# A change to a kernel

A Trainium2 kernel in raw Bass. Each change is traced through the code before it is run; then its result is given, and at the end why.

## The inputs

The reference program's inputs, by name, type and shape:

~~~text
x: float32 [128, 64, 128]
ctx_1024: float32 [128, 64, 128]
mask_BxS2_if0: int32 [128, 64]
mask_1x1xSxS2_if1: int32 [1, 1, 64, 64]
L0_attn_Wq: float32 [128, 128]
L0_attn_bq: float32 [128]
L0_attn_Wk: float32 [128, 128]
L0_attn_bk: float32 [128]
L0_attn_Wv: float32 [128, 128]
L0_attn_bv: float32 [128]
L0_attn_dist_emb: float32 [255, 8]
L0_attn_Wo: float32 [128, 128]
L0_attn_bo: float32 [128]
L0_attn_ln_gamma: float32 [128]
L0_attn_ln_beta: float32 [128]
L0_xattn_Wk: float32 [128, 128]
L0_xattn_bk: float32 [128]
L0_xattn_Wv: float32 [128, 128]
L0_xattn_bv: float32 [128]
L0_xattn_Wq: float32 [128, 128]
L0_xattn_bq: float32 [128]
L0_xattn_Woff: float32 [80, 128]
L0_xattn_boff: float32 [80]
L0_xattn_Wo: float32 [128, 128]
L0_xattn_bo: float32 [128]
L0_ffn_w1: float32 [8, 128, 64]
L0_ffn_b1: float32 [8, 64]
L0_ffn_w2: float32 [8, 64, 128]
L0_ffn_b2: float32 [8, 128]
L0_ffn_centroids: float32 [8, 128]
L0_ffn_w_route: float32 [8, 128]
L1_attn_Wq: float32 [256, 128]
L1_attn_Wkv_down: float32 [64, 128]
L1_attn_Wk_up: float32 [256, 64]
L1_attn_Wv_up: float32 [256, 64]
L1_attn_Wo: float32 [128, 256]
L1_xattn_Wq: float32 [128, 128]
L1_xattn_bq: float32 [128]
L1_xattn_Wk: float32 [128, 128]
L1_xattn_bk: float32 [128]
L1_xattn_Wv: float32 [128, 128]
L1_xattn_bv: float32 [128]
L1_xattn_Wo: float32 [128, 128]
L1_xattn_bo: float32 [128]
L1_ffn_gate_W: float32 [128, 8]
L1_ffn_gate_b: float32 [8]
L1_ffn_expert_W: float32 [8, 128, 128]
L1_ffn_expert_b: float32 [8, 128]
~~~

## The kernel

This version passes the check below. Parts that the changes do not touch are left out, as marked.

~~~python
from contextlib import ExitStack
import concourse.bass as bass
from concourse import mybir
F32 = mybir.dt.float32
F16 = mybir.dt.float16
BF16 = mybir.dt.bfloat16
I32 = mybir.dt.int32
ALU = mybir.AluOpType
ACT = mybir.ActivationFunctionType
AX = mybir.AxisListType.X
# ... lines 11 to 17 stand in the diff
NK = 5
HP = H16 // 2
NS = HP * NK * 2
LAT = 64
E = 8
# ... lines 23 to 25 left out
NEG = -1e9 * float(D8) ** 0.5
EPS_LN = 1e-5
QT = 4
M_SLOTS = 4
UNITS = 512
# ... lines 31 to 43 stand in the diff
    "f1_xT": 1, "f1_shifted": 1, "f1_exp": 1, "f1_p": 1, "f1_rank": 1,
})
# ... lines 46 to 48 left out
def psum_plan():
# ... lines 50 to 55 left out
                before = list(d)[len(d) - n] if len(d) >= n else None
                d[(name, g)] = (len(d) % n, len(d) // n, before)
# ... lines 58 to 65 stand in the diff
        f"{_l}_A": [("M", f"{_l}_xT")],
        f"{_l}_B": [("M", f"{_l}_qk"), ("M", f"{_l}_v")],
# ... lines 68 to 74 left out
STAGE_USES.update({
    "g0_A": [("M", "g0_xT")],
# ... lines 77 to 84 stand in the diff
    "f0_B": [("M", "f0_lg"), ("M", "f0_h")],
    "f0_C": [("M", "f0_gT")],
    "f0_D": [("M", "f0_gb")],
# ... lines 88 to 104 stand in the diff
    READ_BY[f"g0_s{_n}"] = ("g0_sampled", _n + 1)
def spread(ap, axis, n):
    u = ap.unsqueeze(axis)
    shape = list(u.shape)
    shape[axis] = n
    return u.broadcast_to(shape)
def decoder_kernel(nc, A, out):
    tok = lambda a: a.rearrange("b s d -> (b s) d").rearrange("(t p) d -> t p d", p=P)
    x_t, ctx_t, out_t = tok(A["x"]), tok(A["ctx"]), tok(out)
    rel = nc.dram_tensor("rel_scores", [B, S, H16, S], F32, kind="Internal").ap()
    rel_t = rel.rearrange("b l h r -> (b l) (h r)").rearrange("(t p) n -> t p n", p=P)
    with ExitStack() as ctx:
        def sb(name, shape, dt=F32, c=ctx):
            return c.enter_context(nc.sbuf_tensor(name, shape, dt))
        def sem(name):
            return ctx.enter_context(nc.semaphore(name))
        psS = ctx.enter_context(nc.psum_tensor("psS", [P, 2, 2 * UNITS], F32))
        psM = ctx.enter_context(nc.psum_tensor("psM", [P, M_SLOTS, UNITS], F32))
        loaded_weights = sem("loaded_weights")
        prepared = sem("prepared")
        x4_loaded = sem("x4_loaded")
        rel_stored = sem("rel_stored")
        tiles_loaded = sem("tiles_loaded")
        out_stored = sem("out_stored")
        sig = {n: sem(n) for n in SIGNALS}
# ... lines 130 to 135 stand in the diff
        for name, a in A.items():
            if name in ("x", "ctx") or name.startswith("rel_") or name.startswith("bc_"):
                continue
            W[name] = sb("w_" + name, list(a.shape), a.dtype)
        for name, a in A.items():
            if name.startswith("bc_"):
                W[name] = sb("w_" + name, [P, a.shape[-1]])
        c_normT = sb("c_normT", [P, 2 * E])
# ... lines 144 to 152 stand in the diff
        with ExitStack() as c0:
            cn = sb("cn", [E, P], c=c0)
# ... lines 155 to 159 left out
            m2 = sb("m2", [P, S], I32, c=c0)
            with nc.Block() as block:
# ... lines 162 to 179 left out
                def _(dve):
                    steps = [0]
                    def link(ins):
                        steps[0] += 1
                        ins.then_inc(dve_step, 1)
                        dve.wait_ge(dve_step, steps[0])
# ... lines 186 to 194 stand in the diff
                    for p in range(2):
                        dve.tensor_scalar(lsel[:, p, :], W["seq_of_tile"][:, p * TILES:(p + 1) * TILES], lrow[:, 1:2],
                                          None, ALU.mult).then_inc(prepared, 1)
                    link(dve.tensor_tensor(cn2[:, :], W["centroids"][:, :], W["centroids"][:, :], ALU.mult))
                    dve.tensor_reduce(css[:, 0:1], cn2[:, :], AX, ALU.add).then_inc(prepared, 1)
# ... lines 200 to 225 left out
        with ExitStack() as c1:
# ... lines 227 to 259 left out
            with ExitStack() as c2:
# ... lines 261 to 268 left out
                with nc.Fori(0, HP // 2) as it:
                    with nc.Block() as block:
# ... lines 271 to 319 left out
                        def _(sp):
                            for j in range(2):
                                for c in range(NCH // 2):
                                    sp.wait_ge(q_free, j * NCH + 2 * c + 2)
# ... lines 324 to 327 left out
        plan = psum_plan()
        def gs(name, shape, dt=F32):
# ... lines 330 to 378 stand in the diff
            if isinstance(who, tuple):
                after(pe, who[0], g, who[1])
            else:
                after(pe, who, g)
        def fullM(eng, name, g):
            s, n, _ = plan["M"][(name, g)]
            eng.wait_ge(m_full[s], n + 1)
            return psM[:, s, :]
        def takeM(pe, name, g):
            s, _, before = plan["M"][(name, g)]
            if before:
                await_reader(pe, before)
            return psM[:, s, :], m_full[s]
# ... lines 392 to 406 left out
        with nc.Block() as block:
# ... lines 408 to 424 left out
                    pool.memset(table[g][:], 0.0).then_inc(pool_step, 1)
            @block.sync
# ... lines 427 to 433 stand in the diff
            with nc.Block() as block:
# ... lines 435 to 443 stand in the diff
                        sp.dma_start(out_t[bass.ds(it * G + g, 1)].rearrange("o p d -> (o p) d"), x_out[g][:, :]).then_inc(
                            out_stored, 16)
                @block.tensor
                def _(pe):
                    def transpose_x(l, g):
# ... lines 449 to 455 stand in the diff
                            mm = pe.transpose(ps[:, P:2 * P], c_in[g][:, :], ident[:, :])
                        mm.then_inc(full, 1)
# ... lines 458 to 532 left out
                    def sample_inputs(g):
# ... lines 534 to 539 left out
                        for b in range(2):
                            for e in range(2):
                                for p in range(2):
                                    mm = pe.matmul(dst[S * p:S * p + S, b, e, :, :], cT[g][:, b * S + e:(b + 1) * S + e],
                                                   W["g0_wkv"][:, p * P:(p + 1) * P], start=True, stop=True)
                        mm.then_inc(full, 1)
                    def offsets(g):
                        after(pe, "g0_qT", g)
                        ps, full = takeM(pe, "g0_off", g)
                        pe.matmul(ps[:, 0:NS], qk_sb[g][:, 0, :], W["g0_woff"][:, :], start=True, stop=True).then_inc(full, 1)
                    def transpose_idx(g):
                        after(pe, "g0_idx", g)
                        ps, full = takeM(pe, "g0_idxT", g)
# ... lines 553 to 572 stand in the diff
                                    for part in range(3):
# ... lines 574 to 580 stand in the diff
                        after(pe, "f0_xT", g)
                        ps, full = takeM(pe, "f0_lg", g)
                        pe.matmul(ps[:, 0:2 * E], xT[g][:, :], c_normT[:, :], start=True, stop=True).then_inc(full, 1)
                        ps, full = takeM(pe, "f0_h", g)
                        for c in range(4):
                            mm = pe.matmul(ps[:, c * P:(c + 1) * P], W["f0_w1"][:, c * P:(c + 1) * P], xT[g][:, :],
# ... lines 587 to 592 left out
                    def spread_gates(g):
                        after(pe, "f0_gatesT", g)
                        ps, full = takeM(pe, "f0_gb", g)
                        for c in range(4):
                            mm = pe.matmul(ps[:, c * P:(c + 1) * P], W["expert_rows"][:, c * P:(c + 1) * P],
                                           latT[g][0:E, :], start=True, stop=True)
                        mm.then_inc(full, 1)
                    def experts_out(g):
                        after(pe, "f0_gated", g)
                        ps, full = takeM(pe, "f0_o", g)
                        for c in range(4):
                            pe.matmul(ps[:, 0:D], hT[g][:, c * P:(c + 1) * P], W["f0_w2"][:, c * D:(c + 1) * D],
                                      start=(c == 0), stop=False)
                        pe.matmul(ps[:, 0:D], latT[g][0:E, :], W["f0_b2"][:, :], start=False, stop=True).then_inc(full, 1)
                    def experts1(g):
                        after(pe, "f1_xT", g)
                        ps, full = takeM(pe, "f1_gs", g)
                        pe.matmul(ps[:, 0:E], xT[g][:, :], W["f1_gw"][:, :], start=True, stop=True).then_inc(full, 1)
# ... lines 611 to 622 stand in the diff
                            if stage in run:
                                run[stage](g)
# ... lines 625 to 634 left out
                def _(act):
                    def copy_xT(l, g):
# ... lines 637 to 639 left out
                        if l == "a0":
                            ins = act.copy(cT[g][:, 0:P], ps[:, P:2 * P])
                            ins.then_inc(sig["a0_cT"], 1)
                            after(act, "a0_cT", g)
                    def copy_qk(l, g):
                        ps = fullM(act, f"{l}_qk", g)
                        if l == "a1":
# ... lines 647 to 654 stand in the diff
                        n = heads_of[l][0] * S
                        after(act, f"{l}_shifted", g)
                        act.activation(probs[g][:, 0:n], probs[g][:, 0:n], ACT.Exp,
                                       scale=R32 if l == "a1" else R8).then_inc(sig[f"{l}_probs"], 1)
# ... lines 659 to 664 stand in the diff
                        act.copy(attT[g][:, 0:n, :].rearrange("p c q -> p (c q)"), ps[:, 0:n * P]).then_inc(sig[f"{l}_ctxT"], 1)
                    def latent(g):
                        ps = fullM(act, "a1_lat", g)
                        act.copy(latT[g][:, :], ps[0:LAT, 0:P]).then_inc(sig["a1_latent"], 1)
                    def high_parts(g):
                        after(act, "g0_kv", g)
                        act.copy(kvc[g][:, 0, :], kv[g][:, :]).then_inc(sig["g0_hi"], 1)
                        after(act, "g0_rest", g)
                        act.copy(kvc[g][:, 1, :], kv[g][:, :]).then_inc(sig["g0_mid"], 1)
                    def hats(g):
                        after(act, "g0_dist", g)
                        act.activation(dist[g][:, :, :], dist[g][:, :, :], ACT.Abs).then_inc(sig["g0_hat"], 1)
# ... lines 677 to 690 stand in the diff
                    def sample_exp(g):
                        after(act, "g0_shifted", g)
                        act.activation(small[g][:, 1, :], small[g][:, 1, :], ACT.Exp, scale=0.5 * R8).then_inc(sig["g0_probs"], 1)
                    def logits(g):
                        ps = fullM(act, "f0_lg", g)
                        act.copy(small[g][:, 2, 0:2 * E], ps[:, 0:2 * E]).then_inc(sig["f0_logits"], 1)
                        ps = fullM(act, "f0_h", g)
                        for c in range(4):
                            act.activation(hT[g][:, c * P:(c + 1) * P], ps[:, c * P:(c + 1) * P], ACT.Gelu,
                                           bias=W["f0_b1"][:, c:c + 1]).then_inc(sig["f0_h"], 1)
                    def gate_exp(g):
                        after(act, "f0_shifted", g)
                        act.activation(small[g][:, 1, 0:E], small[g][:, 1, 0:E], ACT.Exp).then_inc(sig["f0_exp"], 1)
# ... lines 704 to 714 stand in the diff
                        if stage == "g0_G":
# ... lines 716 to 731 left out
                def _(dve):
                    steps = [0]
                    def link(ins):
                        steps[0] += 1
                        ins.then_inc(dve_step, 1)
                        dve.wait_ge(dve_step, steps[0])
                    def bc(name, n=D):
                        return W["bc_" + name][:, 0:n]
                    def values(l, g):
# ... lines 741 to 744 left out
                        for p in range(2):
                            r = slice(S * p, S * p + S)
                            src = ps[r, 0:2 * n * d].rearrange("p (b n d) -> p b n d", b=2, n=n)
                            if l == "a1":
                                ins = dve.tensor_copy(v[r, :, :, p, 0:d], src)
                            else:
                                bias = spread(W[f"bc_{l}_bv"][r, :].rearrange("p (n d) -> p n d", n=n), 1, 2)
                                ins = dve.tensor_tensor(v[r, :, :, p, 0:d], src, bias, ALU.add)
                            ins.then_inc(sig[f"{l}_v"], 1)
                    def shift(l, g):
                        heads = heads_of[l][0]
                        n = heads * S
                        ps = fullS(dve, f"{l}_scores", g)
                        pr = probs[g][:, 0:n]
# ... lines 759 to 783 stand in the diff
                        o = ps[:, 0:heads * (d + 1)].rearrange("p (h d) -> p h d", h=heads)
                        link(dve.reciprocal(rmax[g][:, 0:heads].unsqueeze(2), o[:, :, d:d + 1]))
                        dve.tensor_tensor(att[g][:, 0:heads * d].rearrange("p (h d) -> p h d", h=heads), o[:, :, 0:d],
                                          spread(rmax[g][:, 0:heads], 2, d), ALU.mult).then_inc(sig[f"{l}_ctx"], 1)
# ... lines 788 to 792 left out
                    def residual(l, g):
                        ps = fullM(dve, f"{l}_o", g)
                        add = x_of[l][g][:, :] if l in ("a1", "f0") else xb[g][:, :]
                        if l in ("a0", "g0", "a2"):
                            after(dve, f"{l}_xb", g)
                        dve.tensor_tensor(hbuf[g][:, :], ps[:, 0:D], add, ALU.add).then_inc(sig[f"{l}_added"], 1)
                        after(dve, f"{l}_added", g)
                        if l == "a0":
                            link(norm("a0i", g, hbuf[g][:, :], None))
                            link(dve.tensor_tensor(hbuf[g][:, :], hbuf[g][:, :], bc("a0_gamma"), ALU.mult))
                            link(dve.tensor_tensor(hbuf[g][:, :], hbuf[g][:, :], bc("a0_beta"), ALU.add))
                            link(dve.tensor_tensor(hbuf[g][:, :], hbuf[g][:, :], x_in[g][:, :], ALU.add))
                        norm(l, g, x_to[l][g][:, :], None).then_inc(sig[f"{l}_x"], 1)
                        after(dve, f"{l}_x", g)
# ... lines 807 to 813 left out
                    def split_parts(g):
# ... lines 815 to 818 left out
                        for p in range(2):
                            r = slice(S * p, S * p + S)
                            for part in range(3):
                                dve.tensor_copy(table[g][r, part, p, :], kvc[g][r, part, :]).then_inc(sig["g0_table"], 1)
                    def positions(g):
# ... lines 824 to 834 stand in the diff
                        for e in range(2):
# ... lines 836 to 896 left out
                    def mixture(g):
                        ps = fullM(dve, "f1_gs", g)
                        lg = small[g][:, 2, :]
# ... lines 900 to 903 left out
                        dve.tensor_scalar(small[g][:, 1, 0:E], lg[:, 0:E], lg[:, 8:9], None, ALU.subtract).then_inc(sig["f1_shifted"], 1)
                    def mixture_gates(g):
                        lg = small[g][:, 2, :]
                        after(dve, "f1_exp", g)
# ... lines 908 to 914 stand in the diff
                        link(dve.tensor_scalar(lg[:, 24:32], lg[:, 24:32], 2.0, None, ALU.is_lt))
                        link(dve.tensor_scalar(lg[:, 32:40], lg[:, 16:24], 0.1, None, ALU.max))
# ... lines 917 to 935 stand in the diff
                            for g in range(G):
                                sampled_attention(g)
# ... lines 938 to 944 stand in the diff
                        for g in range(G):
# ... lines 946 to 953 stand in the diff
                    def link(ins):
# ... lines 955 to 971 stand in the diff
                        pool.tensor_tensor(xb[g][:, :], x_of[l][g][:, :], W[f"bc_{l}_bo"][:, :], ALU.add).then_inc(sig[f"{l}_xb"], 1)
# ... lines 973 to 1006 left out
                        pool.tensor_tensor(idx[g][:, :, 40:80], i0, i0, ALU.mult).then_inc(sig["g0_idx"], 1)
                        link(pool.tensor_tensor(dist[g][:, 0, :], w[2], w[1], ALU.subtract))
                        pool.tensor_scalar(dist[g][:, 1, :], dist[g][:, 0, :], -1.0, None, ALU.add).then_inc(sig["g0_dist"], 1)
                    def ranks_of(g):
# ... lines 1011 to 1021 left out
                        pool.tensor_tensor(r3, r3, e3, ALU.add).then_inc(sig["f1_rank"], 1)
                    def norm_of_x(g):
                        after(pool, "f0_sq", g)
                        pool.tensor_tensor(rstd[g][:, 1:2], rstd[g][:, 0:1], mhalf[:, :], ALU.pow).then_inc(sig["f0_rnorm"], 1)
                    for stage in STAGES:
# ... lines 1027 to 1034 stand in the diff
                            elif stage == "g0_C":
                                sampling_index(g)
# ... lines 1037 to 1041 left out
                                ranks_of(g)
                    for g in range(G):
# ... lines 1044 to 1050 stand in the diff
    c = np.ascontiguousarray
    p = np.arange(P)
# ... lines 1053 to 1117 left out
    a["mask_ss"] = c(i["mask_1x1xSxS2_if1"].reshape(S, S))
# ... lines 1119 to 1126 stand in the diff
    a["head16"] = (p[:, None] // D8 == np.arange(H16)[None]).astype(f)
    a["within4"] = (p[:, None] // D8 % 4 == np.arange(4)[None]).astype(f)
# ... lines 1129 to 1144 left out
~~~

## The check

Each version is built for the chip and then run in the instruction-level simulator with its race detector on. The run must end, and the outputs must be finite and agree with the reference within bounds. A version can fail by a data race, a semaphore race, a deadlock, NaN or inf, wrong values, a read of memory that it has not written, or a refusal by the build. The simulator fills memory that was never written with NaN and refuses most reads of bytes that still belong to an earlier tile. The race detector takes semaphore waits and drains, with what follows from them, as order. Queue order serves between TensorE's matmuls and transposes, except in the row-tile case below; on another engine it does not order a compute instruction's write after an earlier compute instruction's read, whatever the distance. It also counts as data races, when nothing orders them, two engines on one PSUM bank and 32-partition quadrant, reads included; two matmuls from different row tiles of one tiling mode into one bank and quadrant; and two Pool instructions in which different Q7 cores both read or both write the same 16 partitions, the cores being counted from each operand's start partition. A wait on an engine's compute instruction covers its earlier compute instructions. Most reads of SBUF or PSUM bytes last written under another tensor's name are refused, padding included.

## Change 1, to the kernel above

~~~diff
--- before.py
+++ after.py
@@ -11,7 +11,7 @@
 B, S, D = 128, 64, 128
 P = 128
 TILES = B * S // P
-G = 2
+G = 4
 TURNS = TILES // G
 H16, D8 = 16, 8
 H8, D32 = 8, 32
@@ -31,13 +31,14 @@
 SIGNALS = {}
 for _l in ("a0", "a1", "a2"):
     SIGNALS.update({
-        f"{_l}_xT": 1, f"{_l}_qk": 2, f"{_l}_masked": 8, f"{_l}_v": 2, f"{_l}_shifted": 1, f"{_l}_probs": 1,
+        f"{_l}_xT": 1, f"{_l}_qk": 2 if _l == "a1" else 5, f"{_l}_masked": 8 if _l == "a1" else 4, f"{_l}_v": 2, f"{_l}_shifted": 1, f"{_l}_probs": 1,
         f"{_l}_probsT0": 1, f"{_l}_probsT1": 1, f"{_l}_ctx": 1, f"{_l}_ctxT": 1, f"{_l}_xb": 1, f"{_l}_added": 1,
     })
 SIGNALS.update({
     "a0_cT": 1, "a1_latent": 1, "a0_x": 1, "a1_x": 1, "a2_x": 1, "g0_x": 1, "f0_x": 1, "f1_x": 1,
     "g0_xT": 1, "g0_qT": 1, "g0_qtok": 1, "g0_pos": 1, "g0_kv": 1, "g0_hi": 1, "g0_rest": 1, "g0_mid": 1,
-    "g0_table": 6, "g0_dist": 1, "g0_idx": 2, "g0_idxT": 1, "g0_hat": 1, "g0_onehotA": 6, "g0_onehotV": 4, "g0_added": 1, "f0_added": 1, "a0_summed": 1, "a2_where": 1, "f1_scored": 1, "f1_mixed": 1, "g0_sampled": 8,
+    "g0_table": 6, "g0_dist": 1, "g0_idx": 2, "g0_idxT": 1, "g0_hat": 1, "g0_onehotA": 7, "g0_onehotV": 3, "g0_added": 1, "f0_added": 1, "a0_summed": 1, "a2_where": 1, "f1_scored": 1, "f1_mixed": 1,
+    "f1_gates": 1, "f1_gatesT": 1, "f1_biased": 1, "g0_sampled": 8,
     "g0_shifted": 1, "g0_probs": 1, "g0_ctx": 1, "g0_ctxT": 1, "g0_xb": 1,
     "f0_xT": 1, "f0_sq": 1, "f0_rnorm": 1, "f0_logits": 1, "f0_h": 4, "f0_shifted": 1, "f0_exp": 1,
     "f0_gates": 1, "f0_gatesT": 1, "f0_gated": 1,
@@ -58,8 +59,8 @@
     return plan
 def attention_stages(l):
     return [f"{l}_A", f"{l}_B", f"{l}_C", f"{l}_D", f"{l}_E", f"{l}_F", f"{l}_G"]
-STAGES = (attention_stages("a0") + [f"g0_{n}" for n in "ABCDEFGH"] + [f"f0_{n}" for n in "ABCDE"]
-          + ["a1_A", "a1_L"] + attention_stages("a1")[1:] + attention_stages("a2") + ["f1_A", "f1_B"])
+STAGES = (attention_stages("a0") + [f"g0_{n}" for n in ("A", "B", "C", "D", "E0", "F0", "E1", "F1", "G", "H")] + [f"f0_{n}" for n in "ABCDE"]
+          + ["a1_A", "a1_L"] + attention_stages("a1")[1:] + attention_stages("a2") + ["f1_A", "f1_B", "f1_C", "f1_D"])
 STAGE_USES = {}
 for _l in ("a0", "a1", "a2"):
     STAGE_USES.update({
@@ -77,8 +78,10 @@
     "g0_B": [("M", "g0_q"), ("M", "g0_kv")],
     "g0_C": [("M", "g0_off")],
     "g0_D": [("M", "g0_idxT")],
-    "g0_E": [("M", f"g0_eq{n}") for n in range(10)],
-    "g0_F": [("M", f"g0_s{n}") for n in range(HP)],
+    "g0_E0": [("M", f"g0_eq{n}") for n in range(5)],
+    "g0_F0": [("M", f"g0_s{n}") for n in range(HP // 2)],
+    "g0_E1": [("M", f"g0_eq{n}") for n in range(5, 10)],
+    "g0_F1": [("M", f"g0_s{n}") for n in range(HP // 2, HP)],
     "g0_G": [("M", "g0_cT")],
     "g0_H": [("M", "g0_o")],
     "f0_A": [("M", "f0_xT")],
@@ -88,17 +91,20 @@
     "f0_E": [("M", "f0_o")],
     "f1_A": [("M", "f1_xT")],
     "f1_B": [("M", "f1_gs"), ("S", "f1_y")],
+    "f1_C": [("M", "f1_gT")],
+    "f1_D": [("M", "f1_b")],
 })
-READ_BY = {"a0_scores": "a0_summed", "a1_scores": "a1_shifted", "a2_scores": "a2_where", "a1_lat": "a1_latent",
+READ_BY = {"a0_scores": "a0_summed", "a1_scores": "a1_shifted", "a2_scores": "a2_shifted", "a1_lat": "a1_latent",
            "g0_xT": "g0_xT", "g0_q": "g0_qtok", "g0_kv": "g0_kv", "g0_off": "g0_pos", "g0_idxT": "g0_idxT",
            "f0_xT": "f0_xT", "f0_lg": "f0_logits", "f0_h": "f0_h", "f0_gT": "f0_gatesT", "f0_gb": "f0_gated",
-           "f1_xT": "f1_xT", "f1_gs": "f1_scored", "f1_y": "f1_mixed", "a0_xT": "a0_cT", "a1_xT": "a1_xT", "a2_xT": "a2_xT"}
+           "f1_xT": "f1_xT", "f1_gs": "f1_scored", "f1_y": "f1_mixed", "f1_gT": "f1_gatesT", "f1_b": "f1_biased", "a0_xT": "a0_cT", "a1_xT": "a1_xT", "a2_xT": "a2_xT"}
 for _l in ("a0", "a1", "a2"):
     READ_BY.update({f"{_l}_qk": f"{_l}_qk", f"{_l}_v": f"{_l}_v", f"{_l}_pT0": f"{_l}_probsT0", f"{_l}_pT1": f"{_l}_probsT1",
                     f"{_l}_pv": f"{_l}_ctx"})
 for _l in ("a0", "g0", "f0", "a1", "a2"):
     READ_BY.update({f"{_l}_cT": f"{_l}_ctxT", f"{_l}_o": f"{_l}_added"})
-ONEHOT_BY = "AVAVAAVAVA"
+ONEHOT_BY = "AVAVAAVAAA"
+IN_FIRST_HALF = {"g0_sampled": 4, "g0_onehotA": ONEHOT_BY[:5].count("A"), "g0_onehotV": ONEHOT_BY[:5].count("V")}
 for _n in range(10):
     READ_BY[f"g0_eq{_n}"] = (f"g0_onehot{ONEHOT_BY[_n]}", ONEHOT_BY[:_n + 1].count(ONEHOT_BY[_n]))
 for _n in range(HP):
@@ -130,6 +136,7 @@
         m_full = [sem(f"m_full{i}") for i in range(M_SLOTS)]
         s_full = [sem(f"s_full{i}") for i in range(2)]
         dve_step = sem("dve_step")
+        rel_loaded = [sem(f"rel_loaded{g}") for g in range(G)]
         pool_step = sem("pool_step")
         turn_sems = range(sig[next(iter(SIGNALS))].num, pool_step.num + 1)
         W = {}
@@ -144,9 +151,10 @@
         lens = sb("lens", [P, TILES])
         lens_inv = sb("lens_inv", [P, TILES])
         lens_pos = sb("lens_pos", [P, TILES])
-        mask01 = sb("mask01", [P, S])
-        maskneg = sb("maskneg", [P, S])
+        masked = sb("masked", [P, S], I32)
+        negs = sb("negs", [P, 1])
         mhalf = sb("mhalf", [P, 1])
+        bqm = {l: sb(f"{l}_bqm", [P, 4]) for l in ("a0", "a2")}
         emb = sb("emb", [P, 2, WIN])
         n_loads = 2 + len(W) + sum(1 for n in W if n.startswith("bc_") and A[n].shape[0] == 2) + 1
         ident = W["ident"]
@@ -186,9 +194,11 @@
                     dve.wait_ge(loaded_weights, 16 * n_loads)
                     link(dve.memset(mhalf[:, :], -0.5))
                     link(dve.tensor_tensor(W["bc_off"][:, :], W["bc_off"][:, :], W["bc_ref"][:, :], ALU.add))
+                    for l in ("a0", "a2"):
+                        link(dve.tensor_scalar(bqm[l][:, :], W["group4"][:, :], W[f"{l}_bq"][:, 0:1], None, ALU.mult))
                     link(dve.tensor_copy(m2[0:S, :], W["mask_ss"][:, :]))
-                    link(dve.tensor_scalar(mask01[:, :], m2[:, :], 0.0, None, ALU.not_equal))
-                    link(dve.tensor_scalar(maskneg[:, :], mask01[:, :], -1.0, -NEG, ALU.add, ALU.mult))
+                    link(dve.tensor_scalar(masked[:, :], m2[:, :], 0.0, None, ALU.is_equal))
+                    link(dve.memset(negs[:, :], NEG))
                     link(dve.tensor_scalar(maskf[:, :], W["mask_bs"][:, :], -1.0, 1.0, ALU.mult, ALU.add))
                     link(dve.tensor_reduce(lrow[:, 0:1], maskf[:, :], AX, ALU.add))
                     link(dve.tensor_scalar(lrow[:, 1:2], lrow[:, 0:1], -1.0, None, ALU.add))
@@ -330,49 +340,54 @@
             return [sb(f"{name}{g}", shape, dt) for g in range(G)]
         x_in = gs("x_in", [P, D])
         c_in = gs("c_in", [P, D])
-        rel_in = gs("rel_in", [P, H16 * S])
+        wide = gs("wide", [P, 2560])
+        mid = gs("mid", [P, 1536])
+        low = gs("low", [P, 1280])
         xT = gs("xT", [P, P])
         cT = gs("cT", [P, P + 1])
         x_a, x_b = gs("x_a", [P, D]), gs("x_b", [P, D])
         xb = gs("xb", [P, D])
-        qk_sb = gs("qk_sb", [P, 4, P])
-        qm = gs("qm", [P, 4, P])
-        kbd = gs("kbd", [P, 2, 2, 4, S])
+        qk_sb = [w[:, 2048:2560].rearrange("p (c q) -> p c q", c=4) for w in wide]
+        qm = [w[:, 1024:1536].rearrange("p (c q) -> p c q", c=4) for w in mid]
+        kbd = [w[:, 0:1024].rearrange("p (t b h r) -> p t b h r", t=2, b=2, h=4) for w in mid]
         v16 = gs("v16", [P, 2, HP, 2, D8 + 1])
         v32 = gs("v32", [P, 2, H8 // 2, 2, D32 + 1])
-        probs = gs("probs", [P, H16 * S])
-        probsT = gs("probsT", [P, HP, P])
+        probs = [w[:, 0:1024] for w in wide]
+        probsT = [w[:, 1024:2048].rearrange("p (n q) -> p n q", n=HP) for w in wide]
         rmax = gs("rmax", [P, H16])
-        att = gs("att", [P, 2 * P])
-        attT = gs("attT", [P, 2, P])
+        mix = gs("mix", [P, 4 * P])
+        att = [w[:, 0:2 * P] for w in mix]
+        attT = [w[:, 2 * P:4 * P].rearrange("p (c q) -> p c q", c=2) for w in mix]
         latT = gs("latT", [LAT, P])
         hbuf = gs("hbuf", [P, D])
         stat = gs("stat", [P, 6])
         mv = gs("mv", [P, 2])
         rstd = gs("rstd", [P, 2])
         x_out = gs("x_out", [P, D])
-        q_tok = gs("q_tok", [P, P])
-        pos = gs("pos", [P, NS])
-        posi = gs("posi", [P, NS], I32)
-        pw = gs("pw", [P, 4, NS])
+        q_tok = hbuf
+        pw = [w[:, 0:4 * NS].rearrange("p (i n) -> p i n", i=4) for w in mix]
+        pos = [w[:, 4 * NS:5 * NS] for w in mix]
+        posi = [w[:, 5 * NS:6 * NS].bitcast(I32) for w in mix]
         dist = gs("dist", [P, 2, NS])
         hat = gs("hat", [P, HP * NK, 2, 2])
         idx = gs("idx", [P, 2, 81])
         idxT = gs("idxT", [81, 2, P], F16)
-        onehot = gs("onehot", [P, HP * NK, P], BF16)
-        kv = gs("kv", [P, UNITS])
-        kvc = gs("kvc", [P, 3, UNITS], BF16)
+        onehot = [w[:, :].bitcast(BF16).rearrange("p (n q) -> p n q", q=P) for w in low]
+        kv = [w[:, 0:UNITS] for w in low]
+        kvc = [w[:, UNITS:1280].bitcast(BF16).rearrange("p (c n) -> p c n", c=3) for w in low]
         table = gs("table", [P, 3, 2, UNITS], BF16)
         small = gs("small", [P, 3, NS])
-        hT = gs("hT", [P, UNITS])
-        bigp = gs("bigp", [P, NS * 2 * D8])
-        wts = gs("wts", [P, 2 * NS])
-        ranks = gs("ranks", [P, E * E])
+        hT = [w[:, 2048:2560] for w in wide]
+        bigp = [w[:, 0:1280] for w in mid]
+        wts = [w[:, 0:2 * NS] for w in low]
+        ranks = [w[:, 2 * NS:2 * NS + E * E] for w in mix]
         lc = gs("lc", [P, 3])
-        samp = gs("samp", [P, HP * NK * 2, 32])
+        samp = [w[:, :].rearrange("p (n w) -> p n w", w=32) for w in wide]
         def after(eng, name, g, k=None):
             per = SIGNALS[name]
-            eng.wait_ge(sig[name], g * per + (per if k is None else k))
+            k = per if k is None else k
+            first = IN_FIRST_HALF.get(name, per)
+            eng.wait_ge(sig[name], g * first + k if k <= first else G * first + g * (per - first) + k - first)
         def await_reader(pe, use):
             name, g = use
             who = READ_BY[name]
@@ -427,7 +442,7 @@
             def _(sp):
                 sp.wait_ge(rel_stored, all_rel)
                 for g in range(G):
-                    for dst, src in ((x_in, x_t), (c_in, ctx_t), (rel_in, rel_t)):
+                    for dst, src in ((x_in, x_t), (c_in, ctx_t)):
                         sp.dma_start(dst[g][:, :], src[g]).then_inc(tiles_loaded, 16)
         nc.all_engine_barrier(sems_to_clear=turn_sems)
         with nc.Fori(0, TURNS) as it:
@@ -435,9 +450,12 @@
                 @block.sync
                 def _(sp):
                     for g in range(G):
+                        sp.dma_start(probs[g], rel_t[bass.ds(it * G + g, 1)].rearrange("o p d -> (o p) d")).then_inc(
+                            rel_loaded[g], 16)
+                    for g in range(G):
                         after(sp, "a0_x", g)
                         nt = ((it + 1) % TURNS) * G + g
-                        for dst, src in ((x_in, x_t), (c_in, ctx_t), (rel_in, rel_t)):
+                        for dst, src in ((x_in, x_t), (c_in, ctx_t)):
                             sp.dma_start(dst[g][:, :], src[bass.ds(nt, 1)].rearrange("o p d -> (o p) d")).then_inc(tiles_loaded, 16)
                     for g in range(G):
                         after(sp, "out_x", g)
@@ -449,7 +467,7 @@
                         if l in x_ready:
                             after(pe, x_ready[l], g)
                         elif g == 0:
-                            pe.wait_ge(tiles_loaded, (it + 1) * (16 * 3 * G))
+                            pe.wait_ge(tiles_loaded, (it + 1) * (16 * 2 * G))
                         ps, full = takeM(pe, f"{l}_xT", g)
                         mm = pe.transpose(ps[:, 0:P], x_of[l][g][:, :], ident[:, :])
                         if l == "a0":
@@ -553,20 +571,21 @@
                         for c in range(2):
                             mm = pe.transpose(ps[0:81, c * P:(c + 1) * P], idx[g][:, c, :], ident[:, :])
                         mm.then_inc(full, 1)
-                    def spread_idx(g):
+                    def spread_idx(g, hf):
                         after(pe, "g0_idxT", g)
-                        for u in range(10):
+                        for u in range(5 * hf, 5 * hf + 5):
                             ps, full = takeM(pe, f"g0_eq{u}", g)
                             for i in range(4):
                                 half, n = divmod(4 * u + i, 20)
                                 mm = pe.matmul(ps[:, i * P:(i + 1) * P], W["spread"][:, n * P:(n + 1) * P],
                                                idxT[g][:, half, :], start=True, stop=True)
                             mm.then_inc(full, 1)
-                    def sample(g):
+                    def sample(g, hf):
                         after(pe, "g0_table", g)
-                        after(pe, "g0_onehotA", g)
-                        after(pe, "g0_onehotV", g)
-                        for n in range(HP):
+                        upto = 5 * hf + 5
+                        after(pe, "g0_onehotA", g, ONEHOT_BY[:upto].count("A"))
+                        after(pe, "g0_onehotV", g, ONEHOT_BY[:upto].count("V"))
+                        for n in range(4 * hf, 4 * hf + 4):
                             ps, full = takeM(pe, f"g0_s{n}", g)
                             for b in range(2):
                                 for k in range(NK):
@@ -574,7 +593,7 @@
                                         rhs = table[g][:, part, :, (b * HP + n) * 32:(b * HP + n + 1) * 32].rearrange(
                                             "p h (w d) -> p w h d", d=D8)
                                         mm = pe.matmul(ps[b * S:(b + 1) * S, k * 64:(k + 1) * 64],
-                                                       onehot[g][:, n * NK + k, b * S:(b + 1) * S], rhs,
+                                                       onehot[g][:, (n - 4 * hf) * NK + k, b * S:(b + 1) * S], rhs,
                                                        start=(part == 0), stop=(part == 2))
                             mm.then_inc(full, 1)
                     def router(g):
@@ -611,12 +630,22 @@
                         ps, full = takeS(pe, "f1_y", g)
                         for c in range(2):
                             o = ps[:, c * UNITS:(c + 1) * UNITS]
-                            pe.matmul(o, xT[g][:, :], W["f1_w"][:, c * UNITS:(c + 1) * UNITS], start=True, stop=False)
-                            mm = pe.matmul(o, W["ones_row"][:, :], W["f1_b"][:, c * UNITS:(c + 1) * UNITS], start=False, stop=True)
+                            mm = pe.matmul(o, xT[g][:, :], W["f1_w"][:, c * UNITS:(c + 1) * UNITS], start=True, stop=True)
                         mm.then_inc(full, 1)
-                    run = {"g0_B": sample_inputs, "g0_C": offsets, "g0_D": transpose_idx, "g0_E": spread_idx, "g0_F": sample,
+                    def transpose_gates1(g):
+                        after(pe, "f1_gates", g)
+                        ps, full = takeM(pe, "f1_gT", g)
+                        pe.transpose(ps[0:E, 0:P], small[g][:, 0, 0:E], ident[:, :]).then_inc(full, 1)
+                    def expert_bias(g):
+                        after(pe, "f1_gatesT", g)
+                        ps, full = takeM(pe, "f1_b", g)
+                        pe.matmul(ps[:, 0:D], latT[g][0:E, :], W["f1_b"][:, :], start=True, stop=True).then_inc(full, 1)
+                    run = {"g0_B": sample_inputs, "g0_C": offsets, "g0_D": transpose_idx,
+                           "g0_E0": lambda g: spread_idx(g, 0), "g0_F0": lambda g: sample(g, 0),
+                           "g0_E1": lambda g: spread_idx(g, 1), "g0_F1": lambda g: sample(g, 1),
                            "f0_B": router, "f0_C": transpose_gates, "f0_D": spread_gates, "f0_E": experts_out,
-                           "a1_L": latent, "f1_B": experts1}
+                           "a1_L": latent, "f1_B": experts1,
+                           "f1_C": transpose_gates1, "f1_D": expert_bias}
                     for stage in STAGES:
                         l, s = stage.split("_")
                         for g in range(G):
@@ -647,8 +676,9 @@
                             act.copy(qk_sb[g][:, 0:2, :].rearrange("p c q -> p (c q)"), ps[:, 0:2 * P]).then_inc(sig["a1_qk"], 1)
                             act.copy(qk_sb[g][:, 2:4, :].rearrange("p c q -> p (c q)"), ps[:, 2 * P:4 * P]).then_inc(sig["a1_qk"], 1)
                         else:
-                            act.activation(qk_sb[g][:, 0, :], ps[:, 0:P], ACT.Identity,
-                                           bias=W[f"{l}_bq"][:, 0:1]).then_inc(sig[f"{l}_qk"], 1)
+                            for c in range(4):
+                                act.activation(qm[g][:, c, :], ps[:, 0:P], ACT.Identity, bias=bqm[l][:, c:c + 1],
+                                               scale=W["group4"][:, c:c + 1]).then_inc(sig[f"{l}_qk"], 1)
                             act.activation(qk_sb[g][:, 1, :], ps[:, P:2 * P], ACT.Identity,
                                            bias=W[f"{l}_bk"][:, 0:1]).then_inc(sig[f"{l}_qk"], 1)
                     def exponential(l, g):
@@ -659,6 +689,9 @@
                     def copy_probsT(l, g):
                         ps = fullM(act, f"{l}_pT0", g)
                         act.copy(probsT[g][:, 0:4, :].rearrange("p n q -> p (n q)"), ps).then_inc(sig[f"{l}_probsT0"], 1)
+                        if l != "a1":
+                            ps = fullM(act, f"{l}_pT1", g)
+                            act.copy(probsT[g][:, 4:8, :].rearrange("p n q -> p (n q)"), ps).then_inc(sig[f"{l}_probsT1"], 1)
                     def copy_ctxT(l, g):
                         ps = fullM(act, f"{l}_cT", g)
                         n = 2 if l == "a1" else 1
@@ -677,14 +710,15 @@
                     def idxT_copy(g):
                         ps = fullM(act, "g0_idxT", g)
                         act.copy(idxT[g][:, :, :].rearrange("p c q -> p (c q)"), ps[0:81, 0:2 * P]).then_inc(sig["g0_idxT"], 1)
-                    def onehots(g):
-                        for u in range(10):
+                    def onehots(g, hf):
+                        after(act, "g0_table", g)
+                        for u in range(5 * hf, 5 * hf + 5):
                             if ONEHOT_BY[u] == "A":
                                 ps = fullM(act, f"g0_eq{u}", g)
-                                act.activation(onehot[g][:, 4 * u:4 * u + 4, :].rearrange("p n q -> p (n q)"), ps,
+                                act.activation(onehot[g][:, 4 * u - 20 * hf:4 * u - 20 * hf + 4, :].rearrange("p n q -> p (n q)"), ps,
                                                ACT.Relu).then_inc(sig["g0_onehotA"], 1)
-                    def copy_samples(g):
-                        for n in range(HP):
+                    def copy_samples(g, hf):
+                        for n in range(4 * hf, 4 * hf + 4):
                             ps = fullM(act, f"g0_s{n}", g)
                             act.copy(samp[g][:, n * 10:(n + 1) * 10, :].rearrange("p n w -> p (n w)"), ps[:, 0:NK * 64]).then_inc(
                                 sig["g0_sampled"], 1)
@@ -704,11 +738,15 @@
                     def gatesT(g):
                         ps = fullM(act, "f0_gT", g)
                         act.copy(latT[g][0:E, :], ps[0:E, 0:P]).then_inc(sig["f0_gatesT"], 1)
+                    def gatesT1(g):
+                        ps = fullM(act, "f1_gT", g)
+                        act.copy(latT[g][0:E, :], ps[0:E, 0:P]).then_inc(sig["f1_gatesT"], 1)
                     def gate1_exp(g):
                         after(act, "f1_shifted", g)
                         act.activation(small[g][:, 1, 0:E], small[g][:, 1, 0:E], ACT.Exp).then_inc(sig["f1_exp"], 1)
-                    run = {"g0_B": [high_parts], "g0_C": [hats], "g0_D": [idxT_copy], "g0_E": [onehots],
-                           "g0_F": [copy_samples], "f0_B": [logits], "f0_C": [gatesT], "a1_L": [latent], "f1_B": [gate1_exp],
+                    run = {"g0_B": [high_parts], "g0_C": [hats], "g0_D": [idxT_copy], "g0_E0": [lambda g: onehots(g, 0)],
+                           "g0_F0": [lambda g: copy_samples(g, 0)], "g0_E1": [lambda g: onehots(g, 1)],
+                           "g0_F1": [lambda g: copy_samples(g, 1)], "f1_C": [gatesT1], "f1_D": [], "f0_B": [logits], "f0_C": [gatesT], "a1_L": [latent], "f1_B": [gate1_exp],
                            "f0_D": [], "f0_E": [], "g0_H": []}
                     for stage in STAGES:
                         l, s = stage.split("_")
@@ -759,25 +797,26 @@
                         pr3 = pr.rearrange("p (h r) -> p h r", r=S)
                         src = ps[:, 0:n]
                         if l == "a0":
-                            dve.tensor_tensor(pr, src, rel_in[g][:, :], ALU.add).then_inc(sig["a0_summed"], 1)
+                            dve.wait_ge(rel_loaded[g], 16)
+                            dve.tensor_tensor(pr, src, pr, ALU.add).then_inc(sig["a0_summed"], 1)
                             after(dve, "a0_summed", g)
                             src = pr
                         if l == "a2":
-                            m = spread(mask01[:, :], 1, heads)
-                            mn = spread(maskneg[:, :], 1, heads)
-                            dve.tensor_tensor(pr3, src.rearrange("p (h r) -> p h r", r=S), m, ALU.mult).then_inc(sig["a2_where"], 1)
+                            dve.copy_predicated(src.rearrange("p (h r) -> p h r", r=S), spread(masked[:, :], 1, heads),
+                                                spread(negs[:, 0:1].broadcast_to([P, heads]), 2, S)).then_inc(sig["a2_where"], 1)
                             after(dve, "a2_where", g)
-                            link(dve.tensor_tensor(pr3, pr3, mn, ALU.add))
-                            src = pr
                         link(dve.tensor_reduce(rmax[g][:, 0:heads], src.rearrange("p (h r) -> p h r", r=S), AX, ALU.max))
                         dve.tensor_tensor(pr3, src.rearrange("p (h r) -> p h r", r=S),
                                           spread(rmax[g][:, 0:heads], 2, S),
                                           ALU.subtract).then_inc(sig[f"{l}_shifted"], 1)
-                    def copy_probsT(l, g):
-                        if l != "a1":
-                            ps = fullM(dve, f"{l}_pT1", g)
-                            dve.tensor_copy(probsT[g][:, 4:8, :], ps.rearrange("p (n q) -> p n q", n=4)).then_inc(
-                                sig[f"{l}_probsT1"], 1)
+                    def masks(l, g):
+                        after(dve, f"{l}_qk", g)
+                        for t in range(2 if l == "a1" else 1):
+                            src = qk_sb[g][:, 2 + t if l == "a1" else 1, :].rearrange("p (b r) -> p b r", b=2)
+                            m = W["group4"] if l == "a1" else W["within4"]
+                            for c in range(4):
+                                dve.tensor_scalar(kbd[g][:, t, :, c, :], src, m[:, c:c + 1], None,
+                                                  ALU.mult).then_inc(sig[f"{l}_masked"], 1)
                     def normalise(l, g):
                         heads, d = heads_of[l]
                         ps = fullM(dve, f"{l}_pv", g)
@@ -824,11 +863,13 @@
                         ps = fullM(dve, "g0_off", g)
                         dve.scalar_tensor_tensor(out=pos[g][:, :], in0=ps[:, 0:NS], scalar=W["query_pos"][:, 0:1],
                                                  in1=bc("off", NS), op0=ALU.add, op1=ALU.add).then_inc(sig["g0_pos"], 1)
-                    def onehots(g):
-                        for u in range(10):
+                    def onehots(g, hf):
+                        if hf:
+                            after(dve, "g0_sampled", g, 4)
+                        for u in range(5 * hf, 5 * hf + 5):
                             if ONEHOT_BY[u] == "V":
                                 ps = fullM(dve, f"g0_eq{u}", g)
-                                dve.tensor_scalar(onehot[g][:, 4 * u:4 * u + 4, :].rearrange("p n q -> p (n q)"), ps, 0.0,
+                                dve.tensor_scalar(onehot[g][:, 4 * u - 20 * hf:4 * u - 20 * hf + 4, :].rearrange("p n q -> p (n q)"), ps, 0.0,
                                                   None, ALU.max).then_inc(sig["g0_onehotV"], 1)
                     def hat_weights(g):
                         after(dve, "g0_hat", g)
@@ -908,7 +949,7 @@
                         link(dve.tensor_reduce(lg[:, 9:10], small[g][:, 1, 0:E], AX, ALU.add))
                         link(dve.reciprocal(lg[:, 10:11], lg[:, 9:10]))
                         dve.tensor_scalar(lg[:, 16:24], small[g][:, 1, 0:E], lg[:, 10:11], None, ALU.mult).then_inc(sig["f1_p"], 1)
-                    def mixture_out(g):
+                    def mixture_weights(g):
                         lg = small[g][:, 2, :]
                         after(dve, "f1_rank", g)
                         link(dve.tensor_reduce(lg[:, 24:32], ranks[g][:, :].rearrange("p (a b) -> p a b", a=E), AX, ALU.add))
@@ -917,19 +958,27 @@
                         link(dve.tensor_tensor(lg[:, 32:40], lg[:, 32:40], lg[:, 24:32], ALU.mult))
                         link(dve.tensor_reduce(lg[:, 11:12], lg[:, 32:40], AX, ALU.add))
                         link(dve.reciprocal(lg[:, 12:13], lg[:, 11:12]))
-                        link(dve.tensor_scalar(lg[:, 40:48], lg[:, 32:40], lg[:, 12:13], 0.5, ALU.mult, ALU.mult))
+                        dve.tensor_scalar(small[g][:, 0, 0:E], lg[:, 32:40], lg[:, 12:13], 0.5, ALU.mult,
+                                          ALU.mult).then_inc(sig["f1_gates"], 1)
+                    def mixture_out(g):
+                        after(dve, "f1_gates", g)
                         ps = fullS(dve, "f1_y", g)
                         dve.tensor_tensor(probs[g][:, :].rearrange("p (e f) -> p e f", e=E), ps.rearrange("p (e f) -> p e f", e=E),
-                                          spread(lg[:, 40:48], 2, D), ALU.mult).then_inc(sig["f1_mixed"], 1)
+                                          spread(small[g][:, 0, 0:E], 2, D), ALU.mult).then_inc(sig["f1_mixed"], 1)
                         after(dve, "f1_mixed", g)
                         link(dve.tensor_reduce(att[g][:, 0:D], probs[g][:, :].rearrange("p (e f) -> p f e", e=E), AX, ALU.add))
                         link(dve.tensor_tensor(hbuf[g][:, :], att[g][:, 0:D], x_a[g][:, :], ALU.add))
+                    def finish(g):
+                        ps = fullM(dve, "f1_b", g)
+                        dve.tensor_tensor(hbuf[g][:, :], ps[:, 0:D], hbuf[g][:, :], ALU.add).then_inc(sig["f1_biased"], 1)
+                        after(dve, "f1_biased", g)
                         ins = norm("f1", g, x_out[g][:, :], None)
                         ins.then_inc(sig["out_x"], 1)
-                    run = {"g0_B": [sample_inputs, split_parts], "g0_C": [positions], "g0_D": [hat_weights], "g0_E": [onehots],
-                           "g0_F": [], "g0_G": [], "g0_H": [lambda g: residual("g0", g)],
+                    run = {"g0_B": [sample_inputs, split_parts], "g0_C": [positions], "g0_D": [hat_weights], "g0_E0": [lambda g: onehots(g, 0)],
+                           "g0_F0": [], "g0_E1": [lambda g: onehots(g, 1)], "g0_F1": [], "g0_G": [], "g0_H": [lambda g: residual("g0", g)],
                            "f0_A": [squares], "f0_B": [route], "f0_C": [], "f0_D": [gate_hidden], "f0_E": [lambda g: residual("f0", g)],
-                           "a1_L": [], "f1_B": []}
+                           "a1_L": [], "f1_B": [],
+                           "f1_C": [mixture_out], "f1_D": [finish]}
                     for stage in STAGES:
                         l, s = stage.split("_")
                         if stage == "g0_G":
@@ -938,7 +987,7 @@
                             continue
                         if stage == "f1_B":
                             dve.wait_ge(out_stored, it * (16 * G) + 1)
-                            for f in (mixture, mixture_gates, mixture_out):
+                            for f in (mixture, mixture_gates, mixture_weights):
                                 for g in range(G):
                                     f(g)
                             continue
@@ -946,8 +995,10 @@
                             if stage in run:
                                 for f in run[stage]:
                                     f(g)
-                            elif s in "BCDEG":
-                                {"B": values, "C": shift, "D": copy_probsT, "E": normalise, "G": residual}[s](l, g)
+                            elif s in "BCEG":
+                                if s == "B":
+                                    masks(l, g)
+                                {"B": values, "C": shift, "E": normalise, "G": residual}[s](l, g)
                 @block.gpsimd
                 def _(pool):
                     steps = [0]
@@ -955,17 +1006,6 @@
                         steps[0] += 1
                         ins.then_inc(pool_step, 1)
                         pool.wait_ge(pool_step, steps[0])
-                    def masks(l, g):
-                        after(pool, f"{l}_qk", g)
-                        for c in range(4 if l != "a1" else 0):
-                            pool.tensor_scalar(qm[g][:, c, :], qk_sb[g][:, 0, :], W["group4"][:, c:c + 1], None,
-                                               ALU.mult).then_inc(sig[f"{l}_masked"], 1)
-                        for t in range(2 if l == "a1" else 1):
-                            src = qk_sb[g][:, 2 + t if l == "a1" else 1, :].rearrange("p (b r) -> p b r", b=2)
-                            m = W["group4"] if l == "a1" else W["within4"]
-                            for c in range(4):
-                                pool.tensor_scalar(kbd[g][:, t, :, c, :], src, m[:, c:c + 1], None,
-                                                   ALU.mult).then_inc(sig[f"{l}_masked"], 1)
                     def bias_residual(l, g):
                         if l in x_ready:
                             after(pool, x_ready[l], g)
@@ -1027,8 +1067,9 @@
                         l, s = stage.split("_")
                         for g in range(G):
                             if l in ("a0", "a1", "a2") and s == "B":
-                                masks(l, g)
                                 if l != "a1":
+                                    if l == "a0":
+                                        after(pool, "a0_xT", g)
                                     bias_residual(l, g)
                             elif stage == "g0_B":
                                 bias_residual("g0", g)
@@ -1044,7 +1085,7 @@
                         rsqrt("f1", g, EPS_LN)
             nc.all_engine_barrier(sems_to_clear=turn_sems)
         nc.sync.wait_ge(out_stored, 16 * TILES + 1)
-        nc.sync.wait_ge(tiles_loaded, 16 * 3 * G * (TURNS + 1))
+        nc.sync.wait_ge(tiles_loaded, 16 * 2 * G * (TURNS + 1))
 def _layout(i):
     import numpy as np
     f = np.float32
@@ -1119,8 +1160,7 @@
     a["f1_gw"] = i["L1_ffn_gate_W"]
     a["bc_f1_gb"] = i["L1_ffn_gate_b"][None]
     a["f1_w"] = c(i["L1_ffn_expert_W"].transpose(1, 0, 2).reshape(D, E * D))
-    a["f1_b"] = i["L1_ffn_expert_b"].reshape(1, E * D)
-    a["ones_row"] = np.ones((1, P), f)
+    a["f1_b"] = i["L1_ffn_expert_b"]
     e = np.arange(E)
     a["bc_lower"] = (e[None, :] < e[:, None]).reshape(1, E * E).astype(f)
     a["ident"] = np.eye(P, dtype=f)
~~~

### Trace

1. Hunks in order.
 - `G = 4`, so TURNS = 16.
 - SIGNALS: qk 5, masked 4 for a0 and a2, onehotA 7, onehotV 3, three new f1 signals.
 - STAGES: `g0_E`/`g0_F` split into halves; `f1_C`, `f1_D` added.
 - STAGE_USES, READ_BY, ONEHOT_BY, IN_FIRST_HALF follow that.
 - `rel_loaded[g]` semaphores; `masked` and `negs` replace the mask pair; `bqm` is added.
 - Buffers become views of `wide`, `mid`, `low`, `mix`; `q_tok = hbuf`.
 - SP loads rel into `probs[g]` at turn start; tiles_loaded counts 2 loads per tile.
 - PE: halves of spread_idx and sample; the f1 bias by its own matmul.
 - ACT: qm, pT1, onehot halves, `gatesT1`.
 - DVE: `copy_predicated`, kbd masks, `mixture_weights`, `mixture_out` (now f1_C), `finish` (f1_D).
 - Pool: masks removed, a wait on `a0_xT` added. `f1_b` becomes [E, D]; `ones_row` goes.

2. Half counts. `ONEHOT_BY = "AVAVAAVAAA"`: the first five give A 3, V 2; all ten give 7 and 3, equal to SIGNALS. `after` for g = 1, k = 7 on onehotA: 4·3 + 1·4 + 7 − 3 = 20. Increments by then: 12 from the first half, 4 from g0's second half, 4 from g1's: 20. For `g0_sampled`, g = 3, k = 8: 16 + 12 + 4 = 32, the total. Counts agree.

3. Can the second onehot half overwrite blocks that PE still reads? ACT passes `copy_samples(g, 0)`, which waits for each `g0_s0..3` to be full, before it reaches E1; DVE has `after(dve, "g0_sampled", g, 4)`. Both waits follow the sampling matmuls. The index `(n - 4 * hf) * NK + k` spans 0 to 19, as do the writes `4 * u - 20 * hf` to +3. Closed.

4. Can the first half overwrite kv or kvc, which share `low`? ACT waits for `g0_table`, incremented by the DVE copies that read kvc. DVE itself reads kvc and later writes onehot, and queue order does not cover that. Its `fullM(dve, "g0_eq1", g)` follows g0_idxT, which follows idx, which follows `g0_pos`, a DVE instruction after split_parts. That chain is the order.

5. qm moved from Pool to ACT. PE's wait lines for the scores are left out, but the signal it used, `masked`, now comes from DVE after `after(dve, f"{l}_qk", g)`, which needs all 5 ACT increments. So qm is covered if PE waits for masked as before. The value is group4·q + group4·bq, since `bqm` is the product of the two; the [P,1] scale and bias are legal for ScalarE.

6. rel into `probs`. The DMA starts after the barrier that ends the previous turn; DVE does `dve.wait_ge(rel_loaded[g], 16)` before reading. There is one semaphore per buffer, and it lies between dve_step and pool_step, so `turn_sems` clears it. tiles_loaded: 2·4·16 = 128 per turn, matching `(it + 1) * (16 * 2 * G)`. Pool's read of x_in at a0 is covered by `a0_xT`, behind PE's wait for the loads.

7. `copy_predicated` writes the fp32 scores in PSUM, a 4-byte write that the Trainium skill's PSUM page allows. The mask is int32 and is 1 where the source mask is 0; the datum is NEG. The result equals the former multiply and add. The PSUM slot is now read last by the subtraction, and READ_BY names `a2_shifted`. No fault here.

8. `samp` covers all 2560 floats of `wide`; probs, probsT, qk_sb and hT are dead or ordered through x when it is written, and DVE's last samp reads precede g0_x. `bigp` over kbd and qm has the same order. The sampled_attention lines are left out.

9. SBUF. A group now takes about 10,400 floats, 41.6 KB, so four take 166 KB; before, two took about 153 KB. The weights shrink by about 4 KB. The whole total cannot be formed from the printed lines.

10. PSUM slots with G = 4. M has four slots, S has two: `psS` is [P, 2, 2 * UNITS] and `s_full` has two semaphores. For the scores in stage C, PE needs scores(g − 2) read; DVE does `shift` g by g, so g0's read needs nothing from g2. Question: does the same hold for `f1_y`, whose reader is `f1_mixed`?

11. PE in f1_B runs experts1(0), (1), (2), (3). Each issues `f1_gs` for g, then `takeS(pe, "f1_y", g)`. The four S uses of f1_y alternate over the two slots, so y(2) has y(0) as its predecessor in the plan, and y(3) has y(1). With G = 2, y(0) and y(1) followed only a2_scores. takeS itself is left out; the plan's `before` and takeM show the form, and READ_BY has an entry `"f1_y": "f1_mixed"` for that wait.

12. DVE in f1_B runs `for f in (mixture, mixture_gates, mixture_weights)` with `for g in range(G)` inside. So mixture(0), (1), (2), (3) all come before any later function, and `f1_mixed` is incremented only in `mixture_out`, now at stage f1_C.

13. By hand. PE issues gs(0), y(0), gs(1), y(1), gs(2), then waits at takeS for y(2) until `f1_mixed` reaches 1. DVE does mixture(0), (1), (2): gs(0..2) are full. mixture(3) begins with `ps = fullM(dve, "f1_gs", g)` and waits for gs(3). gs(3) stands behind the y(2) wait in PE's one stream. PE needs DVE's f1_mixed(0), which stands behind mixture(3) in DVE's stream. Neither engine can move.

14. Could anything else free it? `f1_mixed` has no incrementer but mixture_out. Pool's ranks_of and ACT's gate1_exp only serve DVE. TensorE reordering pulls weight loads ahead, not matmuls or waits. The cycle closes in the first turn, on every schedule. Keeping mixture_out third in f1_B would close it too, since mixture(3) comes first in either place; G = 4 is what creates it.

15. Were takeS not to wait, y(2) would overwrite y(0) before mixture_out reads it; the READ_BY entry speaks for the wait. The f1 bias path itself, gates to transpose to latT to matmul, has its waits. Forecast: the first turn stops at f1_B, with PE waiting for the S slot of y(0) and DVE waiting for f1_gs of g = 3. This is certain on every schedule and outranks the unformed space total.

Verdict before the run: it deadlocks (chance of passing: 4 in 100).

### Result

The version deadlocked.

~~~text
DeadlockException: Deadlock detected!
simulate(): machine quiescent with 42 timeline(s) still parked — deadlock:
  core 0 I-3324: parked on SemWait { wait: SyncWait { sync_type: semaphore, id: 170, ant_name: Some("f1_mixed"), wait_mode: sem_ge_imm, wait_value: Some(1), wait_reg: None }, receive_overhead_ns: 29 }
  core 0 I-3797: parked on SemWait { wait: SyncWait { sync_type: semaphore, id: 191, ant_name: Some("f1_shifted"), wait_mode: sem_ge_imm, wait_value: Some(4), wait_reg: None }, receive_overhead_ns: 8 }
  core 0 I-4642: parked on SemWait { wait: SyncWait { sync_type: semaphore, id: 213, ant_name: Some("m_full3"), wait_mode: sem_ge_imm, wait_value: Some(57), wait_reg: None }, receive_overhead_ns: 7 }
[cut]
~~~

## Trying a fix

Step 13 found it: `f1_mixed` at 1 is PE's wait for y(2), `f1_shifted` at 4 ACT's for g = 3, `m_full3` at 57 likely DVE's for gs(3); the rest is cut. All gs must precede any blocked y; issuing y in `f1_C`, beside `mixture_out`, supplies that.

~~~diff
--- before.py
+++ after.py
@@ -91,6 +91,6 @@
     "f0_E": [("M", "f0_o")],
     "f1_A": [("M", "f1_xT")],
-    "f1_B": [("M", "f1_gs"), ("S", "f1_y")],
-    "f1_C": [("M", "f1_gT")],
+    "f1_B": [("M", "f1_gs")],
+    "f1_C": [("M", "f1_gT"), ("S", "f1_y")],
     "f1_D": [("M", "f1_b")],
 })
@@ -628,4 +628,5 @@
                         ps, full = takeM(pe, "f1_gs", g)
                         pe.matmul(ps[:, 0:E], xT[g][:, :], W["f1_gw"][:, :], start=True, stop=True).then_inc(full, 1)
+                    def expert_products(g):
                         ps, full = takeS(pe, "f1_y", g)
                         for c in range(2):
@@ -646,5 +647,5 @@
                            "f0_B": router, "f0_C": transpose_gates, "f0_D": spread_gates, "f0_E": experts_out,
                            "a1_L": latent, "f1_B": experts1,
-                           "f1_C": transpose_gates1, "f1_D": expert_bias}
+                           "f1_C": lambda g: (transpose_gates1(g), expert_products(g)), "f1_D": expert_bias}
                     for stage in STAGES:
                         l, s = stage.split("_")
~~~

PE now issues gs(0) to gs(3) without an S slot. In `f1_C`, y(2) waits only for `mixture_out(0)`, whose gates and y(0) come earlier; y(3) likewise follows `mixture_out(1)`. `xT` stays unwritten until the next turn, and the order of uses within M and within S is unchanged. No count or space is added. The main risk is a race among the new shared views past the point where the run stopped, hidden until now because the first turn never ended. Chance of passing: 80 in 100.

The patched version passed the check.

The pass confirms that `f1_y` at f1_C frees the ring and that the shared views raise no race in the simulator; the patched version was not run on a chip. The patch cures the fault. It gives up issuing y(g) before the gates are ready, since y(g) now follows `transpose_gates1(g)`. "All gs must precede any blocked y" is too strict: running `mixture` to `mixture_out` group by group would break the cycle too. The owner of `m_full3` was inferred, since the lines that number the slots are partly left out.

## Why change 1 failed

The rule comes from the code and the message: a wait blocks what follows on its engine's stream, so no slot may wait for a reader placed behind work that needs something later in that stream. In the passing kernel `G = 2` protected the same PE order: y(0) and y(1) displaced only a2_scores. A chip would hang too (not run); the Trainium skill's page on debugging hangs lists an unsatisfiable set of semaphore waits as a cause.

The trace in hindsight. Steps 11 to 13 decided it, and they hold: y(2) takes y(0)'s slot, and its reader stands behind mixture(3). The group sum in step 9 recounts to 10,400 floats, 41.6 KB, and the older one to about 153 KB for two.

Step 11 inferred takeS, which is left out; the message confirms its wait. Steps 4, 5 and 8 rested partly on left-out lines. Step 8 did not trace that `qk_sb` also holds the g0 query read by `offsets`; it is dead before samp is written.

The build's success settles the space doubt of step 9. The patched version, with those lines untouched, clears the doubts of steps 4, 5 and 8 in the simulator only.

To carry over. When the number of interleaved groups grows past the slots of a PSUM ring, check for each slot's displaced use that its reader does not stand, on its own engine, behind work that needs what the producing engine issues after the slot wait.
